# A change to a kernel

A Trainium2 kernel in raw Bass. Each change is traced through the code before it is run; then its result is given, and at the end why.

## The inputs

From the reference program:

~~~python
kernel_name = 'mk_perceiver_d4_seqx_r8_809cb6'
~~~

The reference program's inputs, by name, type and shape:

~~~text
x: float32 [2, 128, 256]
ctx_2048: float32 [2, 2048, 256]
mask_BxS2_bk0: bool [2, 2048]
mask_BxSxS2_ff0: float32 [2, 128, 2048]
L0_attn_norm1_w: float32 [256]
L0_attn_wq: float32 [256, 128]
L0_attn_wk: float32 [256, 128]
L0_attn_wv: float32 [256, 256]
L0_attn_w_ig: float32 [256, 8]
L0_attn_b_ig: float32 [8]
L0_attn_w_fg: float32 [256, 8]
L0_attn_b_fg: float32 [8]
L0_attn_w_og: float32 [256, 256]
L0_attn_mh_w: float32 [256]
L0_attn_w_out: float32 [256, 256]
L0_attn_norm2_w: float32 [256]
L0_attn_w_gate: float32 [256, 1024]
L0_attn_w_up: float32 [256, 1024]
L0_attn_w_down: float32 [1024, 256]
L0_ffn_wg: float32 [16, 256]
L0_ffn_shared_w1: float32 [512, 256]
L0_ffn_shared_w3: float32 [512, 256]
L0_ffn_shared_w2: float32 [256, 512]
L0_ffn_expert_w1: float32 [16, 256, 256]
L0_ffn_expert_w3: float32 [16, 256, 256]
L0_ffn_expert_w2: float32 [16, 256, 256]
L1_attn_w_qkv: float32 [768, 256]
L1_attn_b_qkv: float32 [768]
L1_attn_w_out: float32 [256, 256]
L1_attn_b_out: float32 [256]
L1_ffn_weight: float32 [256, 256]
L1_ffn_bias: float32 [256]
L2_xattn_wq: float32 [256, 256]
L2_xattn_bq: float32 [256]
L2_xattn_wk: float32 [256, 256]
L2_xattn_bk: float32 [256]
L2_xattn_wv: float32 [256, 256]
L2_xattn_bv: float32 [256]
L2_xattn_wo: float32 [256, 256]
L2_xattn_bo: float32 [256]
L2_attn_Wq: float32 [256, 256]
L2_attn_Wk: float32 [256, 64]
L2_attn_Wv: float32 [256, 64]
L2_attn_Wo: float32 [256, 256]
L2_ffn_factors: float32 [8, 256, 256]
L2_ffn_bias: float32 [256]
L3_xattn_wq: float32 [256, 2048]
L3_xattn_wk: float32 [256, 512]
L3_xattn_wv: float32 [256, 512]
L3_xattn_wo: float32 [2048, 256]
L3_xattn_wk_ctx: float32 [256, 512]
L3_xattn_wv_ctx: float32 [256, 512]
L3_xattn_q_norm_w: float32 [128]
L3_xattn_k_norm_w: float32 [128]
L3_attn_Wq: float32 [256, 256]
L3_attn_bq: float32 [256]
L3_attn_Wk: float32 [256, 128]
L3_attn_bk: float32 [128]
L3_attn_Wv: float32 [256, 128]
L3_attn_bv: float32 [128]
L3_attn_Wo: float32 [256, 256]
L3_attn_bo: float32 [256]
L3_attn_lq1: float32 [8]
L3_attn_lk1: float32 [8]
L3_attn_lq2: float32 [8]
L3_attn_lk2: float32 [8]
L3_attn_g_subln: float32 [16]
L3_ffn_w_gating: float32 [2, 256, 1024]
L3_ffn_w_linear: float32 [1024, 256]
~~~

## The kernel

This version passes the check below. Parts that the changes do not touch are left out, as marked.

~~~python
from contextlib import ExitStack
import concourse.bass as bass
from concourse import mybir
F32 = mybir.dt.float32
BF16 = mybir.dt.bfloat16
U8 = mybir.dt.uint8
ALU = mybir.AluOpType
ACT = mybir.ActivationFunctionType
AX = mybir.AxisListType
P = 128
B = 2
D = 256
DC = D // P
TOK = B * P
M = 2048
MC = M // P
VH = 8 * 17
BIG = 1e30
# ... lines 19 to 27 left out
    def step(self, ins):
        self.k += 1
        ins.then_inc(self.sem, 1)
        self.eng.wait_ge(self.sem, self.value())
# ... lines 32 to 53 left out
        self.ap, self.at, o = ap, {}, 0
# ... lines 55 to 57 left out
    def __call__(self, name, chunks=None):
# ... lines 59 to 61 left out
class Core:
# ... lines 63 to 66 left out
        self.const = Cols(sb("const", width(CONST)), CONST)
# ... lines 68 to 73 left out
        self.vv = sb("vv", 4 * MC * VH)
        self.big = sb("big", 12288)
        self.prob = sb("prob", 2 * (M + P))
# ... lines 77 to 82 left out
        self.xT = sb("xT", B * D).rearrange("p (b c t) -> p b c t", b=B, c=DC)
        self.att = sb("att", B * D).rearrange("p (b d) -> p b d", b=B)
        self.attT = sb("attT", B * D).rearrange("p (b c t) -> p b c t", b=B, c=DC)
        self.qz = sb("qz", 8 * 256)
        self.st = sb("st", 128)
# ... lines 88 to 91 left out
        self.small = sb("small", 512)
        self.ident16 = sb("ident16", P, BF16)
        self.cw = sb("cw", B * BLOCKS_MOE)
        self.ps = ctx.enter_context(nc.psum_tensor("ps", [P, 8, 512], F32))
    def s(self, name):
        if name not in self.sems:
            self.sems[name] = self.ctx.enter_context(self.nc.semaphore(name))
        return self.sems[name]
    def bank(self, i, n=512, k=1):
        if k == 1:
            return self.ps[:, i, 0:n]
        return self.ps[:, i:i + k, :].rearrange("p a n -> p (a n)")[:, 0:n]
def bc(ap, axis, n):
    shape = list(ap.shape)
    shape.insert(axis, n)
    return ap.unsqueeze(axis).broadcast_to(shape)
# ... lines 108 to 115 left out
class Norm:
    @staticmethod
    def vector(k, dve, o, n):
        st = k.st[:, 0:16]
# ... lines 120 to 142 left out
def turn(k, pe, src, bank):
    for b in range(B):
        for c in range(DC):
            o = (b * DC + c) * P
            last = pe.transpose(k.ps[:, bank, o:o + P], src[:, b, c * P:c * P + P], k.const("ident"))
    return last
class Cross:
# ... lines 150 to 154 left out
        self.blocks, self.chunks = blocks, chunks
        self.nk = blocks[-1][1]
        self.turns = (chunks + 3) // 4
        self.query, self.keys, self.values, self.vw, self.scale = query, keys, values, vw, scale
        self.before_max, self.prepare, self.finish = before_max, prepare, finish
        self.prep_steps, self.finish_steps, self.max_steps = prep_steps, finish_steps, max_steps
    def s(self, what):
        return self.k.s(self.name + "_" + what)
    def loop(self, eng):
        return eng.Fori(0, self.groups)
    def prob(self, u):
        return self.k.prob[:, u % 2 * (M + P):u % 2 * (M + P) + self.nk]
    def tensor(self, pe):
        k = self.k
        if self.base == 0:
            pe.sem_inc(self.s("product"), 2)
        def body(g):
            pe.wait_ge(self.s("queries"), g + (self.base_groups + 1))
            for j in range(self.units + 1):
# ... lines 174 to 183 left out
                if j >= 1:
# ... lines 185 to 188 left out
                    for t in range(self.turns + 1):
                        if t < self.turns:
# ... lines 191 to 194 left out
                            last.then_inc(self.s("turned"), 1)
# ... lines 196 to 200 left out
                    last.then_inc(self.s("product"), 1)
        self.run(pe, body)
    def run(self, eng, body, order=None, per=0):
        self.now = 0
# ... lines 205 to 215 left out
    def scalar(self, act):
        k = self.k
        if self.base == 0:
            act.sem_inc(self.s("exp"), 1)
        def body(g):
            for j in range(self.units):
                u = g * self.units + (self.base + j)
                act.wait_ge(self.s("max"), u + 1)
                act.wait_ge(self.s("product"), u + 1)
                act.wait_ge(self.s("finished"), u + 1)
                act.activation(self.prob(j), k.bank(0, self.nk, 5), ACT.Exp, bias=k.st[:, 30 + j % 2:31 + j % 2],
                               scale=self.scale, accum_out=k.st[:, 32 + j % 2:33 + j % 2]).then_inc(self.s("exp"), 1)
        self.run(act, body)
    def vector(self, dve, o):
# ... lines 230 to 233 left out
        def body(g):
            if self.prepare is not None:
                self.prepare(dve, o, g)
                dve.sem_inc(self.s("queries"), 1)
            for j in range(self.units + 1):
                if j < self.units:
                    u = g * self.units + (self.base + j)
                    parts = [(0, 1024), (1024, self.nk)]
                    for h, (lo, hi) in enumerate(parts):
                        dve.wait_ge(self.s("scores"), u * 2 + h + 1)
# ... lines 244 to 247 left out
                if j >= 1:
                    v = g * self.units + (self.base + j - 1)
                    for t in range(self.turns):
                        dve.wait_ge(self.s("turned"), v * self.turns + t + 1)
                        lo, hi = 512 * t, min(512 * t + 512, self.nk)
                        dve.tensor_copy(k.probT[:, lo:hi], k.ps[:, 5 + t % 2, 0:hi - lo]).then_inc(self.s("probT"), 1)
                    dve.wait_ge(self.s("exp"), v + 2)
                    i = (j - 1) % 2
                    o.step(dve.reciprocal(k.st[:, 34 + i:35 + i], k.st[:, 32 + i:33 + i]))
                    dve.wait_ge(self.s("product"), v + 3)
                    self.finish(dve, o, g, j - 1, k.ps[:, 7, 0:self.vw], k.st[:, 34 + i:35 + i]).then_inc(self.s("finished"), 1)
# ... lines 259 to 268 left out
        o.step(dve.tensor_tensor_reduce(out=s, in0=s, in1=mask(g, j, lo, hi), scale=1.0, scalar=-3e38,
                                        op0=ALU.add, op1=ALU.max, accum_out=out))
    return before_max
def layer0_cross(k):
    bias = k.big[:, 0:B * M].rearrange("p (b m) -> p b m", b=B)
    kt = k.kt.rearrange("p (b c m) -> p b c m", b=B, c=DC)
    vv = k.vv.rearrange("p (b c m h n) -> p b c m h n", b=B, c=DC, m=MC, h=8)
# ... lines 276 to 279 left out
    cross = Cross(
        k, "c", 1, B, [(i * 512, i * 512 + 512) for i in range(4)], MC,
        query=None, keys=lambda g, j, c, lo, hi: kt[:, j, c, lo:hi],
        values=lambda g, j, ch: vv[:, j, :, ch, :, 0:16], vw=D, scale=D ** -0.5,
# ... lines 284 to 289 left out
        last = pe.matmul(out, xT[:, b, c], w[:, c, 0:n], start=(c == 0), stop=(c == DC - 1))
# ... lines 291 to 293 left out
        last = pe.matmul(out, w[:, c, lo:lo + P], xT[:, :, c, :], start=(c == 0), stop=(c == DC - 1))
# ... lines 295 to 349 left out
    def add(self, dve, n, r, weight=None):
# ... lines 351 to 395 left out
class Mlstm:
    H, DK, DV = 8, 16, 32
    @staticmethod
    def vector(k, dve, o):
# ... lines 400 to 414 left out
        qz = k.qz.rearrange("p (h t) -> p h t", h=8)
        dve.tensor_tensor(qz, bc(k.ps[:, 0, 0:TOK], 1, 8), bc(k.const("heads16"), 2, TOK), ALU.mult).then_inc(s("m_q"), 1)
# ... lines 417 to 429 left out
        mx = k.small[:, 80:88]
# ... lines 431 to 435 left out
        for b in range(B):
# ... lines 437 to 453 left out
            dve.tensor_copy(k.probT[:, 0:1024], k.bank(1, 1024, 2)).then_inc(s("m_ctc"), 1)
# ... lines 455 to 479 left out
    def gpsimd(k, pool, o):
        s = k.s
        for n in range(3):
            pool.wait_ge(s("sum_squares"), n + 1)
            if n == 1:
                rsqrt_pool(k, pool, o, k.small[:, 120:136], k.small[:, 104:120], 1 / 32, 1e-6, 16).then_inc(s("sum_roots"), 1)
            else:
                rsqrt_pool(k, pool, o, k.st[:, 38:40], k.st[:, 36:38], 1 / D, 1e-6, 2).then_inc(s("sum_roots"), 1)
    @staticmethod
    def scalar(k, act, o):
        s = k.s
        for n in range(3):
            if n == 1:
                act.wait_ge(s("m_proj"), 1)
                act.copy(k.attT.rearrange("p b c t -> p (b c t)")[:, 0:TOK], k.ps[:, 3, 0:256]).then_inc(s("m_copied"), 1)
                act.wait_ge(s("m_proj"), 2)
                act.copy(k.hT[:, 0:512], k.ps[:, 1, :]).then_inc(s("m_copied"), 1)
                act.wait_ge(s("m_proj"), 3)
                act.activation(k.sg[:, 0:512], k.ps[:, 2, :], ACT.Exp, scale=-1.0).then_inc(s("m_copied"), 1)
# ... lines 499 to 502 left out
                act.activation(e, g[:, :, 8:16], ACT.Exp, scale=-15.0).then_inc(s("m_expf"), 1)
                act.wait_ge(s("m_1e"), 1)
                act.activation(e, e, ACT.Ln).then_inc(s("m_l"), 1)
                for b in range(B):
                    act.wait_ge(s("m_dm"), b + 1)
                    act.activation(k.big[:, 1024:2048], k.big[:, 1024:2048], ACT.Exp)
                    act.activation(k.small[:, 88:96], k.small[:, 88:96], ACT.Exp).then_inc(s("m_smat"), 1)
            act.wait_ge(s("m_turned"), n + 1)
            act.copy(k.xT.rearrange("p b c t -> p (b c t)"), k.bank(7)).then_inc(s("m_xT"), 1)
    @staticmethod
    def tensor(k, pe):
        s, w = k.s, k.w0
        def turned(n):
            pe.wait_ge(s("m_hin"), n + 1)
            turn(k, pe, k.att, 7).then_inc(s("m_turned"), 1)
# ... lines 518 to 521 left out
        project_T(k, pe, k.ps[:, 3, 0:256], k.xT, w("wk", DC), 0).then_inc(s("m_proj"), 1)
# ... lines 523 to 530 left out
        qz = k.qz.rearrange("p (h t) -> p h t", h=8)
        kT = k.attT.rearrange("p b c t -> p (b c t)")
        pe.wait_ge(s("m_l"), 1)
        pe.matmul(k.ps[:, 5, 32:48], k.const("upto"), k.small[:, 32:48], start=True, stop=True).then_inc(s("m_nf"), 1)
# ... lines 535 to 566 left out
class Router:
    @staticmethod
    def tensor(k, pe, n):
        pe.wait_ge(k.s("xT"), turned_norms(n))
# ... lines 571 to 605 left out
    def scalar(k, act):
        act.wait_ge(k.s("logits_less_max"), 1)
        act.activation(k.small[:, 288:320], k.small[:, 288:320], ACT.Exp).then_inc(k.s("router_exp"), 1)
# ... lines 609 to 611 left out
class Dense:
    @staticmethod
    def tensor(k, pe):
        s, w = k.s, k.w1
        pe.wait_ge(s("w12_in"), 32)
        pe.wait_ge(s("xT"), turned_norms(4))
# ... lines 618 to 641 left out
        turn(k, pe, k.att, 7).then_inc(s("att_turned"), 1)
# ... lines 643 to 647 left out
    def scalar(k, act):
# ... lines 649 to 651 left out
        for a in range(2):
            for c in range(2):
                i = a * 2 + c
                last = act.activation(k.qz[:, i * TOK:(i + 1) * TOK], k.ps[:, a, c * TOK:(c + 1) * TOK], ACT.Identity,
                                      bias=w("b_qk")[:, i:i + 1])
        last.then_inc(s("d_qk_sb"), 1)
        act.wait_ge(s("d_less"), 1)
        act.activation(k.sg[:, 0:TOK], k.sg[:, 0:TOK], ACT.Exp, scale=D ** -0.5).then_inc(s("d_p"), 1)
        act.wait_ge(s("att_turned"), 1)
        act.copy(flat(k.attT), k.bank(7)).then_inc(s("attT"), 1)
    @staticmethod
    def vector(k, dve, o):
# ... lines 664 to 673 left out
        dve.tensor_tensor(p, sc, bc(m, 2, P), ALU.subtract).then_inc(s("d_less"), 1)
# ... lines 675 to 683 left out
class Quant:
# ... lines 685 to 705 left out
    def weights_tensor(k, pe):
# ... lines 707 to 715 left out
        pe.matmul(k.ps[:, 5, 0:256], k.const("ones"), k.probT[:, 512:768], start=True, stop=True).then_inc(s("quant_t"), 1)
    @staticmethod
    def weights_scalar(k, act):
# ... lines 719 to 721 left out
        act.copy(flat(k.qwrow), k.bank(4, 768, 2)).then_inc(s("quant_ready"), 1)
# ... lines 723 to 734 left out
        o.step(dve.tensor_reduce(sx, src, AX.X, ALU.max, apply_absolute_value=True))
# ... lines 736 to 751 left out
    def gpsimd(k, pool, o):
        pool.wait_ge(k.s("sum_squares"), 4)
        rsqrt_pool(k, pool, o, k.st[:, 38:40], k.st[:, 36:38], 1 / D, 1e-8, 2).then_inc(k.s("sum_roots"), 1)
    @staticmethod
    def tensor(k, pe, n):
        s = k.s
        pe.wait_ge(s("quant_x"), n + 1)
        turn(k, pe, k.att, 7).then_inc(s("quant_turned"), 1)
# ... lines 760 to 766 left out
    def scalar(k, act, n):
        act.wait_ge(k.s("quant_turned"), n + 1)
        act.copy(flat(k.xq), k.bank(7)).then_inc(k.s("quant_xq"), 1)
class Context2:
# ... lines 771 to 805 left out
    def scalar(self, act):
# ... lines 807 to 810 left out
        with act.Fori(0, 4) as i:
            for b in range(B):
                act.wait_ge(s("p2_k"), i * 2 + (b + 1))
                for o in range(2):
                    last = act.activation(k.kt[:, bass.ds(i * 512 + (b * 2 + o) * M, 512)], k.ps[:, 4 * b + o, :], ACT.Identity,
                                          bias=k.w2("bk")[:, o:o + 1])
                last.then_inc(s("p2_k_sb"), 1)
    def vector(self, dve, o):
# ... lines 819 to 821 left out
        vv = k.vv.rearrange("p (b c m h n) -> p b c m h n", b=B, c=DC, m=MC, h=8)
# ... lines 823 to 836 left out
class Heads:
# ... lines 838 to 842 left out
    def s(self, what):
        return self.k.s("heads_" + what)
    def tensor(self, pe, values):
        k = self.k
        qz = k.qz.rearrange("p (s h t) -> p s h t", s=2, h=8)
        n = len(self.units)
        def scores(i):
            half, _, b, _ = self.units[i]
            pe.wait_ge(self.s("qz"), self.base + i + 1)
# ... lines 852 to 856 left out
            last.then_inc(self.s("scores"), 1)
        def turned(j):
            pe.wait_ge(self.s("exp"), self.base + j + 1)
# ... lines 860 to 864 left out
            last.then_inc(self.s("turned"), 1)
        def product(j):
            _, _, b, vcol = self.units[j]
            pe.wait_ge(self.s("probT"), self.base + j + 1)
            if j >= 1:
                pe.wait_ge(self.s("out"), self.base + j)
            for h in range(8):
                last = pe.matmul(k.ps[:, 6, h * self.dv:(h + 1) * self.dv], k.probT[:, h * P:(h + 1) * P],
                                 values(b, vcol(h)), start=True, stop=True)
            last.then_inc(self.s("product"), 1)
# ... lines 875 to 882 left out
    def scalar(self, act):
        k = self.k
        for i in range(len(self.units)):
            e = k.prob[:, i % 2 * 1024:(i % 2 + 1) * 1024]
            act.wait_ge(self.s("masked"), self.base + i + 1)
            act.activation(e, e, ACT.Exp).then_inc(self.s("exp"), 1)
    def vector(self, dve, o, out):
        k = self.k
        qz = k.qz.rearrange("p (s h t) -> p s h t", s=2, h=8)
        m = k.small[:, 340:348]
        n = len(self.units)
        def queries(i):
            half, head, b, _ = self.units[i]
            if i >= 2:
                dve.wait_ge(self.s("scores"), self.base + i - 1)
            dve.tensor_tensor(qz[:, i % 2], bc(self.q[:, half, b * P:(b + 1) * P], 1, 8), bc(self.heads[:, head:head + 8], 2, P),
                              ALU.mult).then_inc(self.s("qz"), 1)
        queries(0)
        queries(1)
        for i in range(n + 2):
            if i < n:
                if i >= 2:
                    dve.wait_ge(self.s("turned"), self.base + i - 1)
                e = k.prob[:, i % 2 * 1024:(i % 2 + 1) * 1024].rearrange("p (h t) -> p h t", h=8)
                dve.wait_ge(self.s("scores"), self.base + i + 1)
                o.step(dve.tensor_tensor(e, k.bank(2 * (i % 2), 1024, 2).rearrange("p (h t) -> p h t", h=8), bc(k.const("neg"), 1, 8), ALU.add))
                o.step(dve.tensor_reduce(m, e, AX.X, ALU.max))
                dve.tensor_tensor(e, e, bc(m, 2, P), ALU.subtract).then_inc(self.s("masked"), 1)
            if i >= 2:
                j = i - 2
                d = k.small[:, 348 + j % 2 * 8:356 + j % 2 * 8]
                dve.wait_ge(self.s("product"), self.base + j + 1)
                dve.tensor_tensor(out(j).rearrange("p (h d) -> p h d", h=8), k.ps[:, 6, 0:8 * self.dv].rearrange("p (h d) -> p h d", h=8),
                                  bc(d, 2, self.dv), ALU.mult).then_inc(self.s("out"), 1)
            if 1 <= i <= n:
                j = i - 1
                d = k.small[:, 348 + j % 2 * 8:356 + j % 2 * 8]
                dve.wait_ge(self.s("turned"), self.base + j + 1)
                dve.tensor_copy(k.probT[:, 0:1024], k.bank(4, 1024, 2)).then_inc(self.s("probT"), 1)
# ... lines 922 to 924 left out
            if i + 2 < n:
                queries(i + 2)
class Grouped:
    def __init__(self, k):
        self.k = k
        units = [(half, 0, b, lambda h, half=half: (half * 8 + h) // 4 * 16) for b in range(B) for half in range(2)]
        self.heads = Heads(k, k.const("heads16"), units, 16, 0)
        self.v = k.prob[:, 3072:3200].rearrange("p (b n) -> p b n", b=B)
    def tensor(self, pe):
        k, s, w = self.k, self.k.s, self.k.w2
        pe.wait_ge(s("xT"), turned_norms(7))
        for a, name in enumerate(("Wq", "Wk")):
            for c in range(2):
                last = project_T(k, pe, k.ps[:, a, c * TOK:(c + 1) * TOK], k.xT, w(name, DC), c * P)
            last.then_inc(s("g2_proj"), 1)
        for b in range(B):
            last = project(k, pe, k.ps[:, 2, b * 64:(b + 1) * 64], k.xT, b, w("Wv", DC), 64)
# ... lines 942 to 945 left out
        turn(k, pe, k.att, 7).then_inc(s("att_turned"), 1)
# ... lines 947 to 950 left out
    def scalar(self, act):
        k, s = self.k, self.k.s
        act.wait_ge(s("g2_proj"), 1)
        act.copy(flat(self.heads.q), k.bank(0)).then_inc(s("g2_q"), 1)
        act.wait_ge(s("g2_proj"), 2)
        act.copy(flat(self.heads.kk), k.bank(1))
        act.wait_ge(s("g2_proj"), 3)
        act.copy(flat(self.v), k.bank(2, 128)).then_inc(s("g2_sb"), 1)
        self.heads.scalar(act)
        act.wait_ge(s("att_turned"), 2)
        act.copy(flat(k.attT), k.bank(7)).then_inc(s("attT"), 1)
# ... lines 962 to 969 left out
class Split:
    def __init__(self, k, scratch):
        self.k, self.scratch = k, scratch
        self.parts = [[v[:, 768 * i:768 * i + 768].bitcast(BF16).rearrange("p (a m) -> p a m", a=3) for i in range(2)] for v in (k.qz, k.probT)]
        self.rest = [v[:, 1536:2048] for v in (k.qz, k.probT)]
# ... lines 975 to 981 left out
    def block(self, eng, o, layer, who, n):
        k, s = self.k, self.k.s
        i, b, c = self.shares[layer][who][n]
        before = n + (len(self.shares[0][who]) if layer else 0)
# ... lines 986 to 992 left out
        o.step(eng.tensor_tensor(rest, key, part[:, 0], ALU.subtract))
        o.step(eng.tensor_copy(part[:, 1], rest))
        o.step(eng.tensor_tensor(part[:, 2], rest, part[:, 1], ALU.subtract))
        return self.where(layer, who, n)
    def where(self, layer, who, n):
        i, b, c = self.shares[layer][who][n]
        before = n + (len(self.shares[0][who]) if layer else 0)
        return self.scratch[layer, b * DC + c].rearrange("a p m -> p a m")[:, :, i * 512:i * 512 + 512], self.parts[who][before % 2]
    def gpsimd(self, pool, o, layer):
        for n in range(len(self.shares[layer][1])):
            to, part = self.block(pool, o, layer, 1, n)
            pool.dma_start(to, part).then_inc(self.k.s("split_out1"), 16)
    def vector(self, dve, o, layer, n):
        self.block(dve, o, layer, 0, n)
        dve.sem_inc(self.k.s("split_ready"), 1)
    def store(self, queue, layer, n):
        queue.wait_ge(self.k.s("split_ready"), n + 1 + (len(self.shares[0][0]) if layer else 0))
        to, part = self.where(layer, 0, n)
        queue.dma_start(to, part).then_inc(self.k.s("split_out0"), 16)
# ... lines 1012 to 1018 stand in the diff
        self.rows = k.kt[:, 0:4096].bitcast(BF16).rearrange("p (s m) -> p s m", s=4)
# ... lines 1020 to 1026 stand in the diff
        return self.k.s("a_" + what)
    def at(self, what, count):
        return self.s(what), self.before.get(what, 0) + count
    def load_keys(self, sp, u):
        src = self.scratch[self.layer, u // 8]
        h = u % 8 * 16
        slot = self.rows[:, u % 4]
        for lo, parts in ((0, 3), (48, 2), (80, 1)):
            sp.dma_start(slot[lo:lo + 16 * parts, :], src[0:parts, h:h + 16, :].rearrange("a d m -> d a m")).then_inc(self.s(f"rows{u % 4}"), 16)
    def values(self, u, ch):
        lo = (u // 8 * MC + ch) * VH + u % 8 * 17
        return self.k.vv[:, lo:lo + 17]
    def split_queries(self, dve, o, source):
        for slot in range(2):
            dve.wait_ge(self.k.s(f"split_out{slot}"), Split.done(self.layer, slot))
        t0 = self.k.prob
        q, rest = t0[:, 0:512], t0[:, 512:1024]
        hi, mid, lo = (t0[:, 1024 + 256 * i:1280 + 256 * i].bitcast(BF16) for i in range(3))
        o.step(dve.tensor_scalar(q, flat(source), 0.25, None, ALU.mult))
        o.step(dve.tensor_copy(hi, q))
        o.step(dve.tensor_tensor(rest, q, hi, ALU.subtract))
        o.step(dve.tensor_copy(mid, rest))
        o.step(dve.tensor_tensor(lo, rest, mid, ALU.subtract))
        st = self.queries[:, 0:32 * P].rearrange("p (u n) -> p u n", n=P)
        for part, lo_, n in ((hi, 0, 3), (mid, 48, 2), (lo, 80, 1)):
            o.step(dve.tensor_copy(st[:, :, lo_:lo_ + 16 * n].rearrange("p u (d a) -> p u d a", a=n),
                                   bc(part.rearrange("p (u d) -> p u d", d=16), 3, n)))
# ... lines 1054 to 1065 stand in the diff
        for i in range(4):
            last = pe.matmul(k.ps[:, 7, P + 17 * i:P + 17 * i + 17], self.ot[:, i], self.sum4, start=True, stop=True)
        last.then_inc(self.s("gathered"), 1)
    def copy_product(self, act, u):
        act.wait_ge(*self.at("product", u + 1))
        if u >= 4:
            act.wait_ge(*self.at("gathered", u // 4))
# ... lines 1073 to 1097 stand in the diff
        two_ones = 1.0 + 0x3F80 / 2 ** 23
        o.step(pool.memset(k.kt[96:99, 0:4096], two_ones))
        pool.sem_inc(self.s("masks"), 1)
    def sync(self, sp, later):
        k = self.k
        for slot in range(2):
            sp.wait_ge(k.s(f"split_out{slot}"), Split.done(0, slot))
        for u in range(32):
            if u >= 4:
                sp.wait_ge(*self.at("keys_queries", 2 * (u - 3)))
            self.load_keys(sp, u)
            if u == 7:
                for to, source, loaded in later:
                    sp.dma_start(to, source).then_inc(k.s(loaded), 16)
    def tensor(self, pe):
        k, s = self.k, self.s
# ... lines 1114 to 1220 stand in the diff
        self.mask = mask
        self.turned = k.qz[:, 0:P].bitcast(BF16).rearrange("p (s t) -> p s t", s=2)
        self.p = [k.prob[:, 0:M], k.prob[:, M:2 * M], k.kt[:, 4096:4096 + M], k.kt[:, 4096 + M:4096 + 2 * M]]
        self.pT = k.big[:, 4096:8192].rearrange("p (s m) -> p s m", s=2)
        self.mx, self.nm = k.st[:, 48:52].rearrange("p (s h) -> p s h", s=2), k.st[:, 52:54]
    def sync(self, sp, later):
        k = self.k
        for slot in range(2):
            sp.wait_ge(k.s(f"split_out{slot}"), Split.done(1, slot))
        for u in range(32):
            if u >= 4:
                sp.wait_ge(*self.at("scores", 2 * (u - 3)))
            self.load_keys(sp, u)
            if u == 7:
                for to, source, loaded in later:
                    sp.dma_start(to, source).then_inc(k.s(loaded), 16)
    def tensor(self, pe):
        k, s = self.k, self.s
        def turn_next(u):
            pe.matmul(k.ps[0:96, 6, 0:P], self.queries[:, u * P:u * P + 96], k.ident16, start=True, stop=True).then_inc(s("turned"), 1)
        def scores(u, h):
            if u >= 1:
                pe.wait_ge(*self.at("reduced", 2 * u + h - 1))
            for n in (2 * h, 2 * h + 1):
                last = pe.matmul(k.ps[:, n, :], self.turned[0:96, u % 2], self.rows[0:96, u % 4, n * 512:(n + 1) * 512], start=True, stop=True)
            last.then_inc(s("scores"), 1)
        def turn_prob(u, n):
            if 4 * u + n >= 2:
                pe.wait_ge(*self.at(f"copied{n % 2}", 2 * u + n // 2))
            for ch in range(4):
                last = pe.transpose(k.ps[:, 4 + n % 2, ch * P:(ch + 1) * P], self.p[u % 4][:, (4 * n + ch) * P:(4 * n + ch + 1) * P], k.const("ident"))
            last.then_inc(s("prob_turned"), 1)
        pe.wait_ge(*self.at("queries", 1))
        turn_next(0)
        for t in range(35):
            if t < 32:
                pe.wait_ge(*self.at("turned_sb", t + 1))
                pe.wait_ge(*self.at(f"rows{t % 4}", 48 * (t // 4 + 1)))
                scores(t, 0)
            if 2 <= t < 34:
                pe.wait_ge(*self.at("exp", 2 * (t - 2) + 2))
                turn_prob(t - 2, 0)
                turn_prob(t - 2, 1)
            if t < 32:
                scores(t, 1)
            if t < 31:
                turn_next(t + 1)
            if t >= 3:
                u = t - 3
                for half in range(2):
                    pe.wait_ge(*self.at(f"copied{half}", 2 * u + 2))
                if u >= 1:
# ... lines 1273 to 1280 stand in the diff
            if t >= 3 and t % 4 == 2:
                self.gather(pe, (t - 6) // 4)
    def copy_prob(self, copy, eng, u, n):
        eng.wait_ge(*self.at("prob_turned", 4 * u + n + 1))
        if u >= 2:
            eng.wait_ge(*self.at("product", u - 1))
        copy(self.pT[:, u % 2, 512 * n:512 * n + 512], self.k.ps[:, 4 + n % 2, :]).then_inc(self.s(f"copied{n % 2}"), 1)
    def scalar(self, act):
        k, s = self.k, self.s
        def turned(u):
            act.wait_ge(*self.at("turned", u + 1))
            if u >= 2:
                act.wait_ge(*self.at("scores", 2 * u - 2))
            act.copy(self.turned[0:96, u % 2], k.ps[0:96, 6, 0:P]).then_inc(s("turned_sb"), 1)
        def exp(u, h):
            e = self.p[u % 4][:, h * 1024:(h + 1) * 1024]
            act.activation(e, e, ACT.Exp, bias=self.nm[:, u % 2:u % 2 + 1]).then_inc(s("exp"), 1)
        turned(0)
        for t in range(35):
            if 1 <= t < 33:
                act.wait_ge(*self.at("shift", t))
                exp(t - 1, 0)
            if 2 <= t < 34:
                self.copy_prob(act.copy, act, t - 2, 0)
            if t < 31:
                turned(t + 1)
            if 1 <= t < 33:
                exp(t - 1, 1)
            if t >= 3:
                self.copy_product(act, t - 3)
            if 2 <= t < 34:
                self.copy_prob(act.copy, act, t - 2, 2)
    def vector(self, dve, o):
        k, s = self.k, self.s
        self.split_queries(dve, o, k.att)
        dve.sem_inc(s("queries"), 1)
        def masked(u, h):
            dve.wait_ge(*self.at("scores", 2 * u + h + 1))
            if u >= 4 and h == 0:
                dve.wait_ge(*self.at("prob_turned", 4 * (u - 3)))
            dve.tensor_tensor_reduce(out=self.p[u % 4][:, h * 1024:(h + 1) * 1024], in0=k.bank(2 * h, 1024, 2),
                                     in1=self.mask[:, u // 16, h * 1024:(h + 1) * 1024], scale=1.0, scalar=-3e38,
                                     op0=ALU.add, op1=ALU.max, accum_out=self.mx[:, u % 2, h:h + 1]).then_inc(s("reduced"), 1)
        for t in range(35):
            if t < 32:
                if t >= 2:
                    dve.wait_ge(*self.at("shift", t - 1))
# ... lines 1328 to 1330 left out
            if t < 32:
                masked(t, 1)
                dve.wait_ge(*self.at("reduced", 2 * t + 2))
                if t >= 2:
                    dve.wait_ge(*self.at("exp", 2 * (t - 2) + 2))
                dve.tensor_reduce(self.nm[:, t % 2:t % 2 + 1], self.mx[:, t % 2], AX.X, ALU.max, negate=True).then_inc(s("shift"), 1)
            if 2 <= t < 34:
                self.copy_prob(dve.tensor_copy, dve, t - 2, 3)
            if t >= 6 and t % 4 == 2:
                self.normalize(dve, o, (t - 6) // 4)
QH, KVH, DH = 16, 4, 128
class Wide:
    def __init__(self, k):
# ... lines 1344 to 1353 left out
        self.heads = k.prob[:, 0:20 * DH]
        self.turned = w2[:, 0:20 * DH]
        self.ssq = k.small[:, 380:400]
        self.rs = k.small[:, 400:420]
        self.cross = [self.make(b) for b in range(B)]
    def make(self, b):
        k = self.k
        def prepare(dve, o, g):
            o.step(dve.tensor_copy(self.qs, k.qz[:, bass.ds(g * 512, 512)]))
        def keys(g, j, c, lo, hi):
            return k.kt[:, bass.ds(g * M + lo, hi - lo)] if lo < M else self.ks[:, bass.ds(g * P, P)]
        def values(g, j, ch):
            return k.vv[:, bass.ds(g * M + ch * P, P)] if ch < MC else self.vs[:, bass.ds(g * P, P)]
        def before_max(dve, o, g, j, lo, hi, out):
# ... lines 1368 to 1390 left out
    def context_tensor(self, pe, b):
        k, s = self.k, self.k.s
        wk, wv = self.kv("wk_ctx", DC), self.kv("wv_ctx", DC)
        with pe.Fori(0, 2) as i:
            for slot in range(2):
# ... lines 1396 to 1402 left out
                def squares(h):
                    pe.wait_ge(s("p3_sq"), n * 4 + (h + 1))
                    pe.matmul(k.ps[:, 2 + h % 2, :], k.const("ones"), self.sq[:, h % 2], start=True, stop=True).then_inc(s("p3_ss"), 1)
# ... lines 1406 to 1417 left out
    def context_scalar(self, act, b):
# ... lines 1419 to 1423 left out
        with act.Fori(0, 2) as i:
            o.enter(i, 4)
            for slot in range(2):
                for h in (0, 2):
                    e = i * 8 + (4 * (4 * b + slot) + h)
                    for hh in (h, h + 1):
                        act.wait_ge(s("p3_k"), e + (hh - h + 1))
                        act.copy(k.kt[:, bass.ds(i * 1024 + (hh * M + slot * 512), 512)], k.ps[:, hh % 2, :]).then_inc(s("p3_raw"), 1)
                    act.wait_ge(s("p3_ss"), e + 2)
                    o.step(act.activation(flat(self.r), k.bank(2, 1024, 2), ACT.Ln, scale=1.0 / DH, bias=k.st[:, 44:45]))
                    act.activation(flat(self.r), flat(self.r), ACT.Exp, scale=-0.5).then_inc(s("p3_r"), 2)
        o.leave(2)
    def context_vector(self, dve, b):
# ... lines 1437 to 1440 left out
        vv = k.vv[:, 0:KVH * M].rearrange("p (h m) -> p h m", h=KVH)
# ... lines 1442 to 1463 left out
    def tensor(self, pe, b):
        k, s = self.k, self.k.s
        if b == 0:
            pe.wait_ge(s("xT"), turned_norms(9))
# ... lines 1468 to 1472 left out
        project(k, pe, k.ps[:, 5, :], k.xT, b, self.kv("wv", DC), 512).then_inc(s("h3_products"), 1)
# ... lines 1474 to 1492 left out
    def scalar(self, act, b, order):
# ... lines 1494 to 1497 left out
        act.copy(self.vs, k.ps[:, 5, :]).then_inc(s("h3_copied"), 1)
# ... lines 1499 to 1501 left out
        act.copy(self.ks, k.ps[:, 4, :]).then_inc(s("h3_copied"), 1)
        self.cross[b].scalar(act)
        act.wait_ge(s("h3_products"), 4 * b + 3)
        act.copy(k.qz, k.bank(0, 2048, 4)).then_inc(s("h3_copied"), 1)
    def vector(self, dve, o, b):
# ... lines 1507 to 1510 left out
        dve.tensor_reduce(self.ssq, t3, AX.X, ALU.add).then_inc(s("h3_ssq"), 1)
# ... lines 1512 to 1532 left out
class Differential:
# ... lines 1534 to 1544 left out
    def tensor(self, pe):
        k, s, w = self.k, self.k.s, self.k.w3
        pe.wait_ge(s("xT"), turned_norms(10))
# ... lines 1548 to 1558 left out
        turn(k, pe, k.att, 7).then_inc(s("att_turned"), 1)
# ... lines 1560 to 1563 left out
    def scalar(self, act):
        k, s, w = self.k, self.k.s, self.k.w3
        act.wait_ge(s("e3_lam"), 1)
        act.activation(k.small[:, 364:366], k.small[:, 364:366], ACT.Exp).then_inc(s("e3_lam_exp"), 1)
        for a, (dst, bias) in enumerate(((self.heads.q, "bq"), (self.heads.kk, "bk"))):
# ... lines 1569 to 1574 left out
        act.copy(flat(k.attT), k.bank(7)).then_inc(s("attT"), 1)
    def vector(self, dve, o):
# ... lines 1577 to 1591 left out
        at = flat(k.att).rearrange("p (h d) -> p h d", d=16)
# ... lines 1593 to 1595 left out
        dve.tensor_reduce(k.small[:, 420:452], sq, AX.X, ALU.add).then_inc(s("sum_squares"), 1)
# ... lines 1597 to 1603 left out
    def gpsimd(self, pool, o):
        pool.wait_ge(self.k.s("sum_squares"), 5)
        rsqrt_pool(self.k, pool, o, self.k.small[:, 452:484], self.k.small[:, 420:452], 1 / 16, 1e-6, 32).then_inc(self.k.s("sum_roots"), 1)
I32 = mybir.dt.int32
EXPONENT = 0x7F800000
class Eight:
# ... lines 1610 to 1630 left out
    def weights_gpsimd(self, pool, o):
        s = self.k.s
        for i in range(3):
# ... lines 1634 to 1636 left out
            pool.tensor_tensor(self.w[:, c], self.raw[:, c], self.tmp[:, c], ALU.subtract).then_inc(s("e8_w"), 1)
    def vector(self, dve, o):
# ... lines 1639 to 1642 left out
        dve.tensor_tensor(x, x, t, ALU.subtract).then_inc(s("quant_x"), 1)
        dve.wait_ge(s("e8_w"), 3)
        hf = self.h.rearrange("p i t -> p (i t)")
        for i in range(2):
# ... lines 1647 to 1655 left out
            dve.tensor_tensor(hf[:, c], a, t, ALU.subtract).then_inc(s("e8_h"), 1)
# ... lines 1657 to 1660 left out
    def scalar(self, act, o):
        k, s = self.k, self.k.s
        act.wait_ge(s("quant_turned"), 4)
        act.copy(flat(k.xq), k.bank(7)).then_inc(s("quant_xq"), 1)
# ... lines 1665 to 1669 left out
    def tensor(self, pe):
        k, s = self.k, self.k.s
        pe.wait_ge(s("quant_x"), 4)
        turn(k, pe, k.xn, 7).then_inc(s("quant_turned"), 1)
# ... lines 1674 to 1689 left out
def build(nc, dram, out):
    with ExitStack() as ctx:
# ... lines 1692 to 1708 left out
        def _(sp):
            sp.dma_start(k.x, dram["x"]).then_inc(s("x_const_in"), 16)
            sp.dma_start(k.const.ap[:, :], dram["const"]).then_inc(s("x_const_in"), 16)
            sp.dma_start(k.qz[:, 0:6 * D], dram["quant"]).then_inc(s("quant_in"), 16)
            sp.dma_start(k.mask8[:, :], dram["mask8"]).then_inc(s("mask8_in"), 16)
            for b in range(B):
                sp.dma_start(k.kt[:, b * 2 * M:(b + 1) * 2 * M], dram["ctxT"][b]).then_inc(s("context_in"), 16)
                sp.dma_start(k.vv[:, b * 32 * VH:(b + 1) * 32 * VH], dram["ctx"][b]).then_inc(s("context_in"), 16)
# ... lines 1717 to 1734 left out
        def _(pe):
# ... lines 1736 to 1739 left out
            pe.wait_ge(s("xT"), 1)
# ... lines 1741 to 1760 left out
            pe.wait_ge(s("xT"), turned_norms(8))
# ... lines 1762 to 1834 left out
        def _(dve):
# ... lines 1836 to 1841 left out
            bias = k.big[:, 0:B * M]
# ... lines 1843 to 1873 left out
            o.step(dve.tensor_tensor(k.x, k.x, bc(k.w1("bias"), 1, B), ALU.add))
# ... lines 1875 to 1905 left out
def rows(w):
# ... lines 1907 to 1979 left out
~~~

## The check

Each version is built for the chip and then run in the instruction-level simulator with its race detector on. The run must end, and the outputs must be finite and agree with the reference within bounds. A version can fail by a data race, a semaphore race, a deadlock, NaN or inf, wrong values, a read of memory that it has not written, or a refusal by the build. The simulator fills memory that was never written with NaN and refuses most reads of bytes that still belong to an earlier tile.

## Change 1, to the kernel above

~~~diff
--- before.py
+++ after.py
@@ -1012,7 +1012,7 @@
 class Keys:
     COLS = 17
     FIRST = {"rows0": 384, "rows1": 384, "rows2": 384, "rows3": 384, "queries": 1, "turned": 34, "turned_sb": 34, "scores": 128,
-             "reduced": 128, "shift": 32, "exp": 96, "product": 32, "ot": 32, "gathered": 8, "out": 8}
+             "reduced": 128, "shift": 32, "exp": 64, "product": 32, "ot": 32, "gathered": 8, "out": 8}
     def __init__(self, k, scratch, layer):
         self.k, self.scratch, self.layer = k, scratch, layer
         self.before = self.FIRST if layer else {}
@@ -1020,7 +1020,7 @@
         self.queries = k.probT[:, 0:33 * P // 2].bitcast(BF16)
         self.ot = flat(k.xn).rearrange("p (s t) -> p s t", s=4)
         xT = flat(k.xT)
-        self.neg_s, self.neg_t, self.neg_upto, self.ones_row = (xT[:, 64 * i:64 * i + 64].bitcast(BF16) for i in range(4))
+        self.neg_s, self.neg_t = (xT[:, 64 * i:64 * i + 64].bitcast(BF16) for i in range(2))
         self.sum4 = xT[:, 256:256 + self.COLS]
         self.inv = k.st[:, 56:60]
     def s(self, what):
@@ -1054,12 +1054,12 @@
         o.step(dve.memset(self.queries.rearrange("p (u n) -> p u n", n=P)[:, :, 96:99], 0.0))
         o.step(dve.memset(self.k.ps[:, 7, 0:P], 0.0))
         o.step(dve.tensor_reduce(self.sum4, self.k.const("ident").rearrange("p (j d) -> p d j", d=32)[:, 0:self.COLS], AX.X, ALU.add))
-    def product(self, pe, u, tiles):
-        k, n = self.k, len(tiles)
-        for i, (p, ch) in enumerate(tiles):
-            g = i % 4
-            last = pe.matmul(k.ps[32 * g:32 * g + 17, 7, 0:P], self.values(u, ch), p, start=(i < 4), stop=(i + 4 >= n))
-        last.then_inc(self.s("product"), 1)
+    def product(self, pe, u, chunks, pT):
+        for ch in chunks:
+            g = ch % 4 * 32
+            last = pe.matmul(self.k.ps[g:g + 17, 7, 0:P], self.values(u, ch), pT[:, ch * P:(ch + 1) * P], start=(ch < 4), stop=(ch + 4 >= MC))
+        if chunks[-1] == MC - 1:
+            last.then_inc(self.s("product"), 1)
     def gather(self, pe, g):
         k = self.k
         pe.wait_ge(*self.at("ot", 4 * g + 4))
@@ -1073,25 +1073,27 @@
         act.copy(self.ot[:, u % 4], self.k.ps[:, 7, 0:P]).then_inc(self.s("ot"), 1)
     def normalize(self, dve, o, g):
         k = self.k
-        y = k.ps[:, 7, P:P + 68].rearrange("p (u n) -> p u n", n=17)
         dve.wait_ge(*self.at("gathered", g + 1))
+        y = self.total(dve, o, g, k.ps[:, 7, P:P + 68].rearrange("p (u n) -> p u n", n=17))
         o.step(dve.reciprocal(self.inv, y[:, :, 16]))
         dve.tensor_tensor(flat(k.att)[:, 64 * g:64 * g + 64].rearrange("p (u d) -> p u d", d=16), y[:, :, 0:16],
                           bc(self.inv, 2, 16), ALU.mult).then_inc(self.s("out"), 1)
+    def total(self, dve, o, g, y):
+        return y
 class Causal(Keys):
     def __init__(self, k, scratch):
         super().__init__(k, scratch, 0)
         self.turned = k.qz[:, 0:256].bitcast(BF16).rearrange("p (s a t) -> p s a t", s=2, a=2)
-        self.pT = k.prob.rearrange("p (s m) -> p s m", s=2)
+        self.dropped = k.qz[:, 512:1056]
+        self.pT = k.prob[:, 0:4096].rearrange("p (s m) -> p s m", s=2)
         self.mx, self.nm, self.limit = k.st[:, 48:53], k.st[:, 53:54], k.st[:, 54:55]
+        self.weight = k.st[:, 60:68].rearrange("p (s u) -> p s u", s=2)
+        self.sums = k.small[:, 0:68]
     def gpsimd(self, pool, o):
         k = self.k
         pool.wait_ge(k.s("block_y"), 22)
         o.step(pool.tensor_copy(self.neg_s, k.const("neg")))
         o.step(pool.tensor_scalar(self.neg_t, k.const("drop_T"), -BIG, None, ALU.mult))
-        o.step(pool.tensor_scalar(self.neg_upto, k.const("upto"), -BIG, None, ALU.mult))
-        o.step(pool.memset(self.ones_row, 0.0))
-        o.step(pool.memset(self.ones_row[96:99, :], 1.0))
         o.step(pool.memset(self.limit, -1e4))
         for slot in range(2):
             pool.wait_ge(k.s(f"split_out{slot}"), Split.done(0, slot))
@@ -1114,107 +1116,136 @@
         def turn_next(u):
             return pe.matmul(k.ps[0:99, 6, P:2 * P], self.queries[:, u * P:u * P + 99], k.ident16, start=True, stop=True)
         def turn_max(u):
+            pe.wait_ge(*self.at("shift", u + 1))
             return pe.matmul(k.ps[0:99, 6, 0:P], self.queries[:, u * P:u * P + 99], k.ident16, start=True, stop=True)
+        def turn(t):
+            if t >= 1:
+                last = turn_max(t - 1)
+            if t < 31:
+                last = turn_next(t + 1)
+            last.then_inc(s("turned"), 1)
         def scores(u, n):
             if 4 * u + n >= 2:
                 pe.wait_ge(*self.at("reduced", 4 * u + n - 1))
-            q = self.turned[0:96, u % 2, 1]
             b = k.ps[:, n % 2, :]
-            last = pe.matmul(b, q, self.rows[0:96, u % 4, n * 512:(n + 1) * 512], start=True, stop=(n < 3))
+            last = pe.matmul(b, self.turned[0:96, u % 2, 1], self.rows[0:96, u % 4, n * 512:(n + 1) * 512], start=True, stop=(n < 3))
             if n == 3:
                 last = pe.matmul(b[:, 384:512], k.ident16, self.neg_s, start=False, stop=True)
             last.then_inc(s("scores"), 1)
         def keys_queries(u, h):
+            if u >= 1:
+                pe.wait_ge(*self.at("exp", 2 * u + h - 1))
             q = self.turned[0:99, u % 2, 0]
             r = self.rows[0:99, u % 4]
             for ch in range(8 * h, 8 * h + 8):
                 out = k.ps[:, 2 + ch // 4, ch % 4 * P:ch % 4 * P + P]
                 last = pe.matmul(out, r[:, ch * P:(ch + 1) * P], q, start=True, stop=(ch < 15))
             if h == 1:
-                pe.matmul(out, k.ident16, self.neg_t, start=False, stop=True)
-                limit = k.ps[:, 6, 2 * P:3 * P]
-                pe.matmul(limit, self.ones_row[0:99, :], q, start=True, stop=False)
-                last = pe.matmul(limit, k.ident16, self.neg_upto, start=False, stop=True)
+                last = pe.matmul(out, k.ident16, self.neg_t, start=False, stop=True)
             last.then_inc(s("keys_queries"), 1)
+        def product(u, h):
+            pe.wait_ge(*self.at("exp", 2 * u + h + 1))
+            if h == 0 and u >= 1:
+                pe.wait_ge(*self.at("ot", u))
+            if h == 0 and u >= 4 and u % 4 == 0:
+                pe.wait_ge(*self.at("out", u // 4))
+            self.product(pe, u, range(8 * h, 8 * h + 8), self.pT[:, u % 2])
         pe.wait_ge(*self.at("queries", 1))
         pe.wait_ge(*self.at("masks", 1))
+        for g in range(4):
+            lo = (g * MC + MC - 1) * VH
+            last = pe.matmul(k.ps[:, 4 + g // 2, g % 2 * VH:g % 2 * VH + VH], k.const("drop_T"), k.vv[:, lo:lo + VH], start=True, stop=True)
+        last.then_inc(s("masks"), 1)
         turn_next(0).then_inc(s("turned"), 1)
-        for t in range(34):
+        pe.wait_ge(*self.at("masks", 3))
+        for t in range(36):
+            now = t >= 7 and t % 4 == 3
+            if t < 34:
+                pe.wait_ge(*self.at("turned_sb", t + 1))
             if t < 32:
-                pe.wait_ge(*self.at("turned_sb", t + 1))
                 pe.wait_ge(*self.at(f"rows{t % 4}", 48 * (t // 4 + 1)))
                 scores(t, 0)
                 scores(t, 1)
+            if 2 <= t < 34:
+                keys_queries(t - 2, 0)
+            if now:
+                self.gather(pe, (t - 7) // 4)
             if t < 33:
-                if t == 32:
-                    pe.wait_ge(*self.at("turned_sb", 33))
-                if t >= 2:
-                    pe.wait_ge(*self.at("exp", 3 * (t - 1)))
-                if t >= 1:
-                    pe.wait_ge(*self.at("shift", t))
-                    last = turn_max(t - 1)
-                if t < 31:
-                    last = turn_next(t + 1)
-                last.then_inc(s("turned"), 1)
-            if t >= 2:
-                u = t - 2
-                pe.wait_ge(*self.at("exp", 3 * u + 3))
-                if u >= 1:
-                    pe.wait_ge(*self.at("ot", u))
-                if u >= 4 and u % 4 == 0:
-                    pe.wait_ge(*self.at("out", u // 4))
-                p = self.pT[:, u % 2]
-                self.product(pe, u, [(p[:, ch * P:(ch + 1) * P], min(ch, MC - 1)) for ch in range(MC + 1)])
+                turn(t)
             if t < 32:
                 scores(t, 2)
-            if 1 <= t < 33:
-                pe.wait_ge(*self.at("turned_sb", t + 2))
-                keys_queries(t - 1, 0)
+            if 3 <= t < 35 and not now:
+                product(t - 3, 0)
             if t < 32:
                 scores(t, 3)
-            if 1 <= t < 33:
-                keys_queries(t - 1, 1)
-            if t >= 2 and t % 4 == 1:
-                self.gather(pe, (t - 5) // 4)
+            if 3 <= t < 35 and now:
+                product(t - 3, 0)
+            if 2 <= t < 34:
+                keys_queries(t - 2, 1)
+            if 3 <= t < 35:
+                product(t - 3, 1)
     def scalar(self, act):
         k, s = self.k, self.s
         bank = k.ps[:, 6, 0:2 * P].rearrange("p (a t) -> p a t", a=2)
+        act.wait_ge(*self.at("masks", 2))
+        act.copy(self.dropped.rearrange("p (a n) -> p a n", a=2), k.ps[:, 4:6, 0:2 * VH]).then_inc(s("masks"), 1)
         act.wait_ge(*self.at("turned", 1))
         act.copy(self.turned[0:99, 0, 1], bank[0:99, 1]).then_inc(s("turned_sb"), 1)
-        for t in range(34):
+        def exp(u, h):
+            if h == 0 and u >= 2:
+                act.wait_ge(*self.at("product", u - 1))
+            act.wait_ge(*self.at("keys_queries", 2 * u + h + 1))
+            act.activation(self.pT[:, u % 2, h * 1024:(h + 1) * 1024], k.bank(2 + 2 * h, 1024, 2), ACT.Exp).then_inc(s("exp"), 1)
+        for t in range(35):
+            if 2 <= t < 34:
+                exp(t - 2, 0)
             if t < 33:
                 lo, hi = (1 if t == 0 else 0), (1 if t >= 31 else 2)
                 act.wait_ge(*self.at("turned", t + 2))
                 act.copy(self.turned[0:99, (t + 1) % 2, lo:hi], bank[0:99, lo:hi]).then_inc(s("turned_sb"), 1)
-            if t >= 2:
-                self.copy_product(act, t - 2)
-            if 1 <= t < 33:
-                u = t - 1
-                p = self.pT[:, u % 2]
-                if u >= 2:
-                    act.wait_ge(*self.at("product", u - 1))
-                for h in range(2):
-                    act.wait_ge(*self.at("keys_queries", 2 * u + h + 1))
-                    act.activation(p[:, h * 1024:(h + 1) * 1024], k.bank(2 + 2 * h, 1024, 2), ACT.Exp).then_inc(s("exp"), 1)
-                act.activation(p[:, 2048:2176], k.ps[:, 6, 2 * P:3 * P], ACT.Exp, bias=self.limit).then_inc(s("exp"), 1)
+            if 2 <= t < 34:
+                exp(t - 2, 1)
+            if t >= 3:
+                self.copy_product(act, t - 3)
+            if t >= 5 and t % 4 == 1:
+                g = (t - 5) // 4
+                act.wait_ge(*self.at("log_weight", g + 1))
+                w = self.weight[:, g % 2]
+                act.activation(w, w, ACT.Exp, bias=self.limit).then_inc(s("weight"), 1)
     def vector(self, dve, o):
         k, s = self.k, self.s
         o.step(dve.tensor_scalar(self.mx[:, 4:5], k.const("neg")[:, P - 1:P], -1.0, -BIG, ALU.mult, ALU.add))
         o.step(dve.tensor_tensor(self.mx[:, 4:5], self.mx[:, 4:5], k.const("neg1e4")[:, P - 1:P], ALU.add))
         self.split_queries(dve, o, k.xn)
         dve.sem_inc(s("queries"), 1)
-        for t in range(32):
-            for n in range(4):
-                dve.wait_ge(*self.at("scores", 4 * t + n + 1))
-                dve.tensor_reduce(self.mx[:, n:n + 1], k.ps[:, n % 2, :], AX.X, ALU.max).then_inc(s("reduced"), 1)
-            dve.wait_ge(*self.at("reduced", 4 * t + 4))
-            o.step(dve.tensor_reduce(self.nm, self.mx, AX.X, ALU.max, negate=True))
-            c = [self.queries[:, t * P + 96 + i:t * P + 97 + i] for i in range(2)]
-            o.step(dve.tensor_copy(c[0], self.nm))
-            dve.tensor_tensor(c[1], self.nm, c[0], ALU.subtract).then_inc(s("shift"), 1)
-            if t >= 5 and t % 4 == 1:
-                self.normalize(dve, o, (t - 5) // 4)
-        self.normalize(dve, o, 7)
+        shifts = self.queries.rearrange("p (u n) -> p u n", n=P)
+        def larger(u, n):
+            dve.wait_ge(*self.at("scores", 4 * u + n + 1))
+            dve.tensor_reduce(self.mx[:, n:n + 1], k.ps[:, n % 2, :], AX.X, ALU.max).then_inc(s("reduced"), 1)
+        for t in range(36):
+            if t < 32:
+                larger(t, 0)
+                larger(t, 1)
+            if t >= 7 and t % 4 == 3:
+                self.normalize(dve, o, (t - 7) // 4)
+            if t < 32:
+                larger(t, 2)
+                larger(t, 3)
+                dve.wait_ge(*self.at("reduced", 4 * t + 4))
+                o.step(dve.tensor_reduce(self.nm, self.mx, AX.X, ALU.max, negate=True))
+                o.step(dve.tensor_copy(shifts[:, t, 96:97], self.nm))
+                dve.tensor_tensor(shifts[:, t, 97:98], self.nm, shifts[:, t, 96:97], ALU.subtract).then_inc(s("shift"), 1)
+                if t % 4 == 3:
+                    dve.wait_ge(*self.at("shift", t + 1))
+                    last = shifts[:, t - 3:t + 1, 96:98]
+                    dve.scalar_tensor_tensor(self.weight[:, t // 4 % 2], last[:, :, 0], 1e4, last[:, :, 1], ALU.min, ALU.add
+                                             ).then_inc(s("log_weight"), 1)
+    def total(self, dve, o, g, y):
+        t = self.sums.rearrange("p (u n) -> p u n", n=17)
+        dve.wait_ge(*self.at("weight", g + 1))
+        o.step(dve.tensor_tensor(t, self.dropped[:, 68 * g:68 * g + 68].rearrange("p (u n) -> p u n", n=17), bc(self.weight[:, g % 2], 2, 17), ALU.mult))
+        o.step(dve.tensor_tensor(t, t, y, ALU.add))
+        return t
 class Masked(Keys):
     def __init__(self, k, scratch, mask):
         super().__init__(k, scratch, 1)
@@ -1273,8 +1304,7 @@
                     pe.wait_ge(*self.at("ot", u))
                 if u >= 4 and u % 4 == 0:
                     pe.wait_ge(*self.at("out", u // 4))
-                p = self.pT[:, u % 2]
-                self.product(pe, u, [(p[:, ch * P:(ch + 1) * P], ch) for ch in range(MC)])
+                self.product(pe, u, range(MC), self.pT[:, u % 2])
             if 2 <= t < 34:
                 turn_prob(t - 2, 2)
                 turn_prob(t - 2, 3)
~~~

### Trace

1. The diff, hunk by hunk.
 - `FIRST["exp"]` goes from 96 to 64.
 - `neg_upto` and `ones_row` leave xT; `neg_s`, `neg_t` and `sum4` keep their columns.
 - `Keys.product` takes chunks and pT, and increments `product` only after chunk 15.
 - `normalize` goes through `total`.
 - `Causal.__init__`: `dropped` at qz 512:1056, pT at prob 0:4096, `weight` at st 60:68, `sums` at small 0:68.
 - `Causal.gpsimd` loses three writes.
 - `Causal.tensor`: four matmuls into banks 4 and 5, then a re-timed loop of 36 trips.
 - `Causal.scalar`: the `dropped` copy, re-timed exps, the weight exp. `Causal.vector`: re-timed, with `log_weight`, plus `total`.
 - `Masked` follows the new `product` signature.

2. Counts that Masked inherits. `exp` is incremented twice per unit: 64. `turned` is 1 + 33 calls of `turn` (t = 0..32) = 34, and `turned_sb` 1 + 33 = 34. `scores` and `reduced` are 4 x 32 = 128, `product` 32, `ot` 32, and `gathered` 8 (t = 7, 11, ..., 35). All match FIRST. `masks`, `weight` and `log_weight` are not waited on by Masked.

3. Is the arithmetic the same? The old limit tile added `neg_upto` and gave keys outside `upto` the weight exp(-max - 1e4), times chunk 15's values. `neg_t` is added through the identity, so `drop_T` is [key, query]. `pe.matmul(..., k.const("drop_T"), k.vv[:, lo:lo + VH])` gives [query, column] sums over the dropped keys. With lo = (g*16 + 15)*136, the column in `dropped` is 136*(u//8) + 17*(u%8) = 17u. Group g of `total` reads 68g:68g+68, which is units 4g..4g+3. The last end is 544, the width of `dropped`. Column 16 carries the dropped count for the denominator, so numerator and denominator both get the term.

4. Is the weight finite and right? The shift's two bf16 parts are hi and lo. The weight is exp(min(hi, 1e4) + lo - 1e4), at most about 1 in rows with dropped keys. `mx[:, 4]` puts -1e4 among the maxima of rows with dropped keys, and a row with none multiplies a zero sum. No infinity appears.

5. Who fills `dropped`, and is qz free? Pool waits for `split_out0` and `split_out1` at `Split.done(0, slot)` before its `masks` increment. PE waits for `masks` 1, its last matmul makes 2, ACT waits for 2, copies, and makes 3. Each increment follows the previous one by a wait, so no wait can be met by the wrong increment. qz 512:1056 overlaps the Split parts at 0:768 and 768:1536, whose layer-0 stores are finished by then. `turned` (0:256) does not overlap. A layer-1 split during Causal would also overwrite `queries` in probT, so it has to come later. Code that moves qz or small elsewhere is left out.

6. Does DVE see the copy? PE waits for `masks` 3 before its loop; `gather` comes later and increments `gathered`; `normalize` waits for it before calling `total`. That chain is complete without relying on ACT order.

7. Banks 4 and 5. PE writes columns 0:272 of each and ACT reads them. `keys_queries(0, 1)` writes them only after `masks` 3. Earlier users belong to the blocks that produced `xn`, before `queries` is incremented; some of their lines are left out.

8. The turned tiles. ACT's copy at t writes slot (t+1)%2, part 0 for unit t-1 and part 1 for unit t+1, bringing `turned_sb` to t+2. At PE trip t the wait is t+1. `scores(t)` needs the copy at t-1, and so does `keys_queries(t-2)`: both t+1. At t = 33 the wait is 34 and unit 31 is read. Can ACT overwrite early? It waits for `turned` t+2, from `turn(t)`, behind `scores(t-1, 3)` and `keys_queries(t-3, 1)`. The Trainium skill states that MATMULs complete in program order. Bank 6 is rewritten only after `turned_sb` t+1.

9. Score banks. `keys_queries(u, 0)` waits for `exp` 2u-1, so banks 2 and 3 are read out; h = 1 waits for 2u, covering 4 and 5. The `neg_t` matmul directly follows chunk 15's start. `scores(t, 2)` waits for `reduced` 4t+1, which is `larger(t, 0)` leaving bank 0. These close.

10. pT and bank 7. `exp(u, 0)` waits for `product` u-1, so unit u-2 has left its slot. `product(u, h)` waits for `exp` 2u+h+1, and for `ot` u before its first start. Chunks 0..3 start the four quadrants and 4..15 accumulate. Could `gather` clear the bits between halves? At trip 7 it follows product 3 and precedes product 4, whose first half waits for `out` 1. No product is open, and DVE's bank 7 read is fenced.

11. Trip 7 for a cycle. PE: `gather(0)` needs `ot` 4, from ACT trip 6. `scores(7, 2)` needs `reduced` 29, before DVE's normalize. DVE's `normalize(0)` needs `gathered` 1 (already issued) and `weight` 1 (ACT trip 5, from `log_weight` at DVE trip 3). `product(4, 0)` then needs `out` 1. ACT trip 7 needs `turned` 9, before that product; `exp(5, 1)` needs `keys_queries(5, 1)`, after it. DVE's `larger(7, 2)` and `larger(7, 3)` follow normalize. Nothing points back.

12. The end. PE at 34 runs product 31, ACT at 34 copies it (`ot` 32), PE at 35 gathers group 7, and DVE at 35 normalizes it. The weight for group 7 comes at ACT trip 33. SP reloads slot u%4 after `keys_queries` 2(u-3), meaning unit u-4, issued at PE trip u-2, before PE needs rows u.

13. Weight slots and operands. Slot g%2 is rewritten at DVE trip 4g+3; `normalize(g-2)` read it at trip 4g-1. The shift columns are read after `shift` t+1. `scalar_tensor_tensor` reads two SBUF bf16 views from partition 0 and writes F32. `total` has two SBUF inputs, then one PSUM input, stepped between. `limit` is written before `masks` 1 and reaches ACT through the chain in step 5.

14. Removed pieces: `neg_upto`, `ones_row` and the limit tile have no reader left. `kt[96:99]` is still set to ones, and query column 98 still zero.

15. Weighing. No failing line was found. The riskiest new access is the `dropped` region of qz, closed by the `split_out` waits before `masks` 1 and by `masks` 3 before the PE loop. What remains is left-out code sharing qz, st 60:68, small 0:68 or banks 4 and 5. The forecast is a pass.

Verdict before the run: it passes the check (chance of passing: 83 in 100).

### Result

The version passed the check.

## Why change 1 passed

A near version failed with a data race:

~~~text
RaceCondition: Single-core race (core 0)
READ(qz) without proper synchronization with prior op WRITE(qz) which is Activation instruction #178, but this READ is only synchronized with Activation instructions through #177.
Prior Instruction I-6355 : ACT TensorCopy wait:S[a_turned]>=34 out=[dt.bfloat16@qz_set+256:[[4096, 99], [1, 128]]] in=[dt.float32@ps_set+3072:[[4096, 99], [1, 128]]]  update:S[a_turned_sb]++1
[cut]
~~~

From that version to this one:

~~~diff
--- before.py
+++ after.py
@@ -1161,5 +1161,5 @@
         for t in range(36):
             now = t >= 7 and t % 4 == 3
-            if t < 33:
+            if t < 34:
                 pe.wait_ge(*self.at("turned_sb", t + 1))
             if t < 32:
@@ -1182,6 +1182,4 @@
                 product(t - 3, 0)
             if 2 <= t < 34:
-                if t == 33:
-                    pe.wait_ge(*self.at("turned_sb", 34))
                 keys_queries(t - 2, 1)
             if 3 <= t < 35:
~~~

The easiest place to break is PE trip 33, the first trip with no scores and no `turn`. `keys_queries(31, 0)` still runs there and reads slot 1, part 0 of `turned`, which ACT fills at its trip 32, the copy that brings `turned_sb` to 34. The passing loop keeps `if t < 34:` in front of `pe.wait_ge(*self.at("turned_sb", t + 1))`, so trip 33 waits for 34 before either half.

The near version stopped that wait at `t < 33` and waited for 34 only before `keys_queries(t - 2, 1)`. The first half had only its own wait, `exp` 2*31 - 1 = 61. That increment is `exp(30, 0)`, which ACT issues at trip 32 immediately before the copy. This fits the message: the read is ordered through #177, and the unordered write is #178.

The printed write waits for `a_turned` 34 (t + 2 at t = 32), reads PSUM offset 3072 (bank 6) and writes bf16 offset 256 (slot 1, part 0). The reader is not named; it is likely the first matmul of `keys_queries(31, 0)`.

The rule comes from the message: a read must be synchronized with the writing engine's instructions through the write, and a wait met by the preceding ACT instruction does not cover it.

On a chip. No chip run of this version is shown, and a pass in the simulator leaves that open.

The trace in hindsight. The forecast was right. Step 8 decided it: it matches `keys_queries(t-2)` to the copy at t-1 and gives "At t = 33 the wait is 34 and unit 31 is read", the wait whose late placing raced in the near version. Step 15 ranked `dropped` as riskiest instead.



Steps 5 and 7 lean partly on left-out lines: when layer 1 is split, and who used banks 4 and 5 before. Steps 3 and 4 rest on constants whose contents are not printed. The pass settles, for the simulator, the sharing of qz, st 60:68, small 0:68 and banks 4 and 5.

To carry over. When a software-pipelined loop is re-timed, check in the drain trips that the wait for a staged operand precedes the first half that reads it; a wait on another semaphore may be met by the producer engine's instruction just before the write.
